# A change to a kernel

A Trainium2 kernel in Tile. Each change is traced through the code before it is run; then its result is given, and at the end why.

## The inputs

From the reference program:

~~~python
kernel_name = 'mk_macaron_d2_jaxref_r8_055f7f'
~~~

The reference program's inputs, by name, type and shape:

~~~text
L0_attn_x: float32 [4, 512, 128]
L0_attn_w_qkv: float32 [128, 384]
L0_attn_w_proj: float32 [128, 128]
L0_attn_b_proj: float32 [128]
L0_ffn_g1: float32 [128]
L0_ffn_Wq: float32 [128, 128]
L0_ffn_Wdkv: float32 [128, 64]
L0_ffn_Wuk: float32 [64, 128]
L0_ffn_Wuv: float32 [64, 128]
L0_ffn_Wo: float32 [128, 128]
L0_ffn_g2: float32 [128]
L0_ffn_gate_w: float32 [128, 8]
L0_ffn_w1: float32 [8, 128, 256]
L0_ffn_w2: float32 [8, 256, 128]
L1_attn_ln1_g: float32 [4, 128]
L1_attn_ln1_b: float32 [4, 128]
L1_attn_Wq: float32 [4, 128, 256]
L1_attn_bq: float32 [4, 256]
L1_attn_Wk: float32 [4, 128, 256]
L1_attn_bk: float32 [4, 256]
L1_attn_w_g: float32 [4, 256, 1]
L1_attn_Wp: float32 [4, 256, 256]
L1_attn_bp: float32 [4, 256]
L1_attn_Wf: float32 [4, 256, 128]
L1_attn_bf: float32 [4, 128]
L1_attn_ln2_g: float32 [4, 128]
L1_attn_ln2_b: float32 [4, 128]
L1_attn_W1: float32 [4, 128, 512]
L1_attn_b1: float32 [4, 512]
L1_attn_W2: float32 [4, 512, 128]
L1_attn_b2: float32 [4, 128]
L1_ffn_Wr: float32 [8, 128]
L1_ffn_Wqkv: float32 [8, 128, 384]
L1_ffn_Wo: float32 [8, 128, 128]
~~~

## The kernel

This version passes the check below. Parts that the changes do not touch are left out, as marked.

~~~python
from contextlib import ExitStack
import concourse.bass as bass
import concourse.tile as tile
from concourse import mybir
from concourse._compat import with_exitstack
from concourse.masks import make_causal_mask, make_identity
F32 = mybir.dt.float32
BF16 = mybir.dt.bfloat16
AF = mybir.ActivationFunctionType
ALU = mybir.AluOpType
AX = mybir.AxisListType
P = 128
B = 4
NC = 4
T = NC * P
NG = 4
NH = 16
HD = P // NH
GAP, LAG = 6, 2
NE = 8
FH = 2
KSEL = T // 8
NPAIR = NE // 2
DEPTH = 4
NROT = 64
HROT = NROT // 2
AT_T, AT_G, YG = P + NROT, P + NROT + 1, P + NROT + 1 + NE
NEG = -1.0e30
# ... lines 29 to 31 left out
def tile_macaron(ctx: ExitStack, tc: tile.TileContext, a: dict, out: bass.AP):
    nc = tc.nc
    const = ctx.enter_context(tc.tile_pool(name="const", bufs=1))
    small = ctx.enter_context(tc.tile_pool(name="small", bufs=4))
    psum = [
        ctx.enter_context(tc.tile_pool(name=f"ps{i}", bufs=1, space=bass.MemoryType.PSUM)) for i in range(8)
    ]
    free, clock = [0.0] * 8, [0.0]
    def bank(hold=1.6):
        i = min(range(8), key=lambda i: free[i])
        free[i] = max(free[i], clock[0]) + hold
        return psum[i].tile([P, T], F32, tag="bank", name="bank")
    def bank_kept():
        i = min(range(8), key=lambda i: free[i])
        free[i] = float("inf")
        def give():
            free[i] = clock[0] + 1.0
        return psum[i].tile([P, T], F32, tag="bank", name="sum"), give
    X = const.tile([P, B, NC, P], F32, name="X")
    Y = const.tile([P, B, NC, P], F32, name="Y")
    for b in range(B):
        nc.sync.dma_start(X[:, b], a["x"][b].rearrange("(c p) d -> p c d", p=P))
    def load(name, shape, src, eng=nc.scalar):
        t = const.tile(shape, F32, name=f"sb_{name}")
        eng.dma_start(t, src)
        return t
# ... lines 58 to 66 left out
    ident = const.tile([P, P], F32, name="ident")
    make_identity(nc, ident)
    ident_h = const.tile([P, P], BF16, name="ident_h")
    nc.vector.tensor_copy(ident_h, ident)
    causal = const.tile([P, T], F32, name="causal")
    nc.gpsimd.memset(causal, 0.0)
    make_causal_mask(nc, causal[:, T - P : T], mask_val=NEG)
    paired = const.tile([P, P], BF16, name="paired")
    make_causal_mask(nc, paired, mask_val=NEG)
    nc.gpsimd.memset(paired[KSEL:P, 0:KSEL], NEG)
    mhalf = const.tile([P, 8], F32, name="mhalf")
    nc.gpsimd.memset(mhalf, -0.5)
    ones = const.tile([P, T], F32, name="ones")
    nc.gpsimd.memset(ones, 1.0)
    zeros = const.tile([4, T], F32, name="zeros")
    nc.gpsimd.memset(zeros, 0.0)
    before = const.tile([P, NE, NE], F32, name="before")
# ... lines 84 to 92 left out
    slots = const.tile([P, KSEL], F32, name="slots")
    nc.gpsimd.iota(
        slots, pattern=[[1, KSEL]], base=1, channel_multiplier=0, allow_small_or_imprecise_dtypes=True
    )
    places = const.tile([P, T], F32, name="places")
# ... lines 98 to 100 left out
    mine = const.tile([P, NPAIR, NE], F32, name="mine")
    nc.gpsimd.memset(mine, 0.0)
    for r in range(NPAIR):
        for i in range(2):
            nc.gpsimd.memset(mine[i * KSEL : (i + 1) * KSEL, r, 2 * r + i : 2 * r + i + 1], 1.0)
    def in_turn(runs):
        t = 0
        while runs:
            for start, run in list(runs):
                if start <= t and next(run, 0) == 0:
                    runs.remove((start, run))
            t += 1
    def rsqrt(src, n):
        r = small.tile([P, 8], F32, name="r")
        nc.gpsimd.tensor_tensor(r[:, 0:n], src, mhalf[:, 0:n], op=ALU.pow)
        return r
    def moments(src, mv=None):
        mv = small.tile([P, NC, 2], F32, name="mv")
        for _ in moments_steps(src, mv):
            pass
        return mv
    def moments_steps(src, mv):
        st = small.tile([P, NC, 6], F32, name="st")
        for c in range(NC):
            nc.vector.bn_stats(st[:, c, :], src[:, c, :])
            if c == 1:
                yield
        for c in range(NC):
            nc.vector.bn_aggr(mv[:, c, :], st[:, c, :])
    def ln_stats(src, eps):
        mv = moments(src)
        v = small.tile([P, NC], F32, name="v")
        nc.gpsimd.tensor_scalar(v, mv[:, :, 1], eps, None, ALU.add)
        return mv, rsqrt(v, NC)
    def ln_apply(dst, src, stats):
        mv, r = stats
        for c in range(NC):
            nc.vector.tensor_scalar(
                dst[:, c, :], src[:, c, :], mv[:, c, 0:1], r[:, c : c + 1], ALU.subtract, ALU.mult
            )
    def layernorm(dst, src, eps):
        ln_apply(dst, src, ln_stats(src, eps))
    def transposed(src):
        ps = bank()
        for c in range(NC):
            nc.tensor.transpose(ps[:, c * P : (c + 1) * P], src[:, c, :], ident)
        return ps
    def by_chunk(ps):
        return ps.rearrange("p (c d) -> p c d", d=P)
    a_wq = a_wk = a_wv = a_wo = a_bo = m_wr = m_wqkv = m_wo = l_cols = l_rows = None
    def load_attention():
        nonlocal a_wq, a_wk, a_wv, a_wo, a_bo
        a_wq = load("a_wq", [P, P], a["a_wq"], nc.sync)
        a_wk = load("a_wk", [P, P], a["a_wk"], nc.sync)
        a_wv = load("a_wv", [P, P], a["a_wv"], nc.sync)
        a_wo = load("a_wo", [P, P], a["a_wo"], nc.sync)
        a_bo = load("a_bo", [P, P], a["a_bo"].partition_broadcast(P), nc.sync)
    def load_later():
        nonlocal m_wr, m_wqkv, m_wo, l_cols, l_rows
        m_wr = load("m_wr", [P, NE], a["m_wr"], nc.scalar)
        m_wqkv = load("m_wqkv", [P, NE, 3 * P], a["m_wqkv"].rearrange("e i j -> i e j"), nc.scalar)
        m_wo = load("m_wo", [P, NE, P], a["m_wo"].rearrange("e j i -> j e i"), nc.scalar)
        l_cols = load("l_cols", [P, DEPTH, COL_N], a["l_cols"], nc.scalar)
        l_rows = load("l_rows", [P, DEPTH, ROW_N], a["l_rows"].partition_broadcast(P), nc.scalar)
    def first_layer():
        with (
            tc.tile_pool(name="wp", bufs=2) as wp,
            tc.tile_pool(name="heads", bufs=1) as hp,
            tc.tile_pool(name="scratch", bufs=2, space=bass.MemoryType.DRAM) as dp,
        ):
            qAs = [hp.tile([P, NG, T], F32, name=f"qA{i}") for i in range(2)]
            kAs = [hp.tile([P, NG, T], F32, name=f"kA{i}") for i in range(2)]
            vAs = [hp.tile([P, NC, NH, 32], F32, name=f"vA{i}") for i in range(2)]
            for i in range(2):
                nc.vector.memset(qAs[i], 0.0)
                nc.gpsimd.memset(kAs[i][P - 32 : P], 0.0)
            for vA in vAs:
                nc.gpsimd.memset(vA, 0.0)
                split = vA.rearrange("p c (u s) k -> p (c u) s k", s=2)
                for i in range(2):
                    nc.gpsimd.memset(split[:, :, i, 16 * i + HD : 16 * i + 2 * HD], 1.0)
            mixed = set()
            def by_columns(ps, w, rhs, start=True, stop=True):
                for j in range(w.shape[-1] // 32):
                    nc.tensor.matmul(
                        ps[32 * j : 32 * j + 32, :],
                        lhsT=w[:, 32 * j : 32 * j + 32],
                        rhs=rhs,
                        start=start,
                        stop=stop,
                        skip_group_check=True,
                    )
            class Task:
                def __init__(self, part, b, k):
                    self.part, self.b, self.k = part, b, k
                    self.causal = part != "full"
                    if self.causal:
                        self.units = []
                        for g in range(0, NG, 2):
                            for pieces in ([(g, 3)], [(g, 2), (g, 0)], [(g, 1), (g + 1, 1)], [(g + 1, 2), (g + 1, 0)], [(g + 1, 3)]):
                                at, unit = 0, []
                                for h, c in pieces:
                                    unit.append((h, c, at, (c + 1) * P))
                                    at += (c + 1) * P
                                self.units.append(unit)
                    else:
                        self.units = [[(g, c, 0, T)] for g in range(NG) for c in range(NC)]
                    self.last = {g: n for n, unit in enumerate(self.units) for g, _, _, _ in unit}
                    i = k % 2
                    self.qA, self.kA, self.vA = qAs[i], kAs[i], vAs[i]
                    self.ready = False
                def prepare(self):
                    b = self.b
                    while self.part == "full" and (0, b) not in mixed:
                        yield
                    h = wp.tile([P, NC, P], F32, name="h")
                    hT = wp.tile([P, T], F32, name="hT", bufs=1)
                    mv = small.tile([P, NC, 2], F32, name="mv")
                    yield from moments_steps(X[:, b], mv)
                    var = mv[:, :, 1]
                    v = small.tile([P, 2 * NC], F32, name="v2")
                    nc.gpsimd.tensor_scalar(v[:, 0:NC], var, 1e-5, None, ALU.add)
                    if self.causal:
                        nc.gpsimd.tensor_scalar(v[:, NC : 2 * NC], var, 1.0 + 1e-6, 1e-11, ALU.mult, ALU.add)
                    n = 2 * NC if self.causal else NC
                    r = rsqrt(v[:, 0:n], n)
                    yield
                    eng = nc.gpsimd if self.k else nc.vector
                    for c in range(NC):
                        at = n - NC + c
                        eng.tensor_scalar(
                            h[:, c, :], X[:, b, c, :], mv[:, c, 0:1], r[:, at : at + 1], ALU.subtract, ALU.mult
                        )
                    yield
                    if self.part == "full":
                        nc.gpsimd.tensor_tensor(
                            X[:, b], X[:, b], a_bo.unsqueeze(1).to_broadcast([P, NC, P]), op=ALU.add
                        )
                        nc.scalar.copy(hT, transposed(h))
                        yield
                        wq, wk, self.wv, src = a_wq, a_wk, a_wv, hT
                    else:
# ... lines 243 to 250 left out
                        src = wp.tile([64, T], F32, name="cT", bufs=1)
# ... lines 252 to 257 left out
                    self.qC = wp.tile([P, T], F32, name="qC", bufs=1)
# ... lines 259 to 262 left out
                    self.kC = wp.tile([P, T], F32, name="kC", bufs=1)
                    nc.scalar.copy(self.kC, ps)
                    self.ready = True
                def spread(self, g, second=None):
                    q, k = nc.sync, second or nc.sync
                    wide = [4, NG, T]
                    if self.k > 1:
                        q.dma_start(self.qA[HD : P : 32, g, :], zeros[0:4, :])
                    for j in range(4):
                        r0 = 32 * j
                        q.dma_start(self.qA[r0 : r0 + HD, g, :], self.qC[r0 + HD * g : r0 + HD * g + HD, :])
                    k.dma_start(self.kA[0 : P - HD * g, g, :], self.kC[HD * g : P, :])
                    if g == NG - 1:
                        k.dma_start(self.kA[HD : P : 32, :, :], ones[0:4, :].unsqueeze(1).to_broadcast(wide))
                def values(self):
                    pv = bank()
                    for c in range(NC):
                        nc.tensor.matmul(
                            pv[:, c * P : (c + 1) * P],
                            lhsT=self.src[:, c * P : (c + 1) * P],
                            rhs=self.wv,
                            start=True,
                            stop=True,
                        )
                    dst = self.vA.rearrange("p c (u s) k -> p (c u) s k", s=2)
                    heads = pv.rearrange("p (u s d) -> p u s d", s=2, d=HD)
                    for i in range(2):
                        nc.scalar.copy(dst[:, :, i, 16 * i : 16 * i + HD], heads[:, :, i, :])
# ... lines 291 to 303 left out
                def divided(self, half, oU):
                    if half == 0:
                        self.o = wp.tile([P, NC, P], F32, name="o")
                    ps = transposed(oU.rearrange("p (c q) -> p c q", q=P))
                    both = ps.rearrange("p (a s k d) -> p a s k d", s=2, k=2, d=HD)
                    r = small.tile([P, NC * 4, 2], F32, name="rt")
# ... lines 310 to 316 left out
                def finish(self, half, oU):
# ... lines 318 to 322 left out
                    oT = wp.tile([P, T], F32, name="oT", bufs=1)
# ... lines 324 to 337 left out
            def step_background():
                if background:
                    clock[0] += 0.4
                    if next(background[0], 0) == 0:
                        background.pop(0)
                for run in list(beside):
                    if next(run, 0) == 0:
                        beside.remove(run)
            class Mixture:
                def __init__(self, task, tT, gates):
                    self.task, self.tT, self.gates = task, tT, gates
                    self.e, self.done, self.spread = 0, 0, {}
                    for e in range(3):
                        self.load(e)
                def load(self, e):
                    self.spread[e] = wp.tile([P, T], F32, name="spread", bufs=4)
                    nc.sync.dma_start(self.spread[e], self.gates[e].partition_broadcast(P))
                def hidden(self):
# ... lines 356 to 360 left out
                    th = wp.tile([P, T], F32, name="th")
                    nc.scalar.activation(th, ph, AF.Tanh, scale=0.5)
                    hid = wp.tile([P, T], F32, name="hid", bufs=5)
                    made.append((self, hid, halves[0]))
                    v = wp.tile([P, T], F32, name="v")
# ... lines 366 to 369 left out
                def combined(self, hid):
                    e, f = divmod(self.done, FH)
                    self.done += 1
                    if self.done == 1:
                        self.acc, self.give = bank_kept()
                    clock[0] += 0.85
                    last = self.done == FH * NE
                    by_columns(self.acc, f_w2[:, e, f, :], hid, self.done == 1, last)
                    if last:
                        beside.append(self.blend())
                def blend(self):
                    b = self.task.b
                    aT = wp.tile([P, T], F32, name="aT", bufs=1)
                    nc.scalar.copy(aT, self.acc)
                    self.give()
                    yield
                    ps = transposed(aT.rearrange("p (c q) -> p c q", q=P))
                    nc.vector.tensor_tensor(X[:, b], by_chunk(ps), X[:, b], ALU.add)
                    mixed.add((self.task.k // (2 * B), b))
            def one_hidden():
                if mixing:
                    mixing[0].hidden()
                    if mixing[0].e == FH * NE:
                        mixing.pop(0)
            def one_combined():
                if made and halves[0] - made[0][2] >= 3:
                    m, hid, _ = made.pop(0)
                    m.combined(hid)
            def attention(loads):
                units = [(t, unit) for t in tasks for unit in t.units]
                nm, es, acc, later = {}, {}, {}, []
                def first(t, c, w):
                    return T - w, NC - 1 - c if t.causal else c
# ... lines 403 to 415 left out
                def reduce_max(n, j, ps):
                    t, unit = units[n]
                    for g, c, at, w in unit:
                        if (t, g) not in nm:
                            nm[t, g] = small.tile([P, NC * 4], F32, name="nm")
                        dst = nm[t, g][:, 4 * c + j : 4 * c + j + 1]
                        src = ps[:, at : at + w]
                        if t.causal:
                            junk = wp.tile([P, T], F32, name="junk", bufs=1)
# ... lines 425 to 429 left out
                def place_maxima(t, g):
                    ps = bank()
                    nc.tensor.transpose(ps[0:16, 0:P], nm.pop((t, g)), ident)
                    mT = wp.tile([16, P], F32, name="mT")
                    nc.scalar.mul(mT, ps[0:16, 0:P], -1.0)
                    for c in range(NC):
                        nc.sync.dma_start(t.qA[HD : P : 32, g, c * P : (c + 1) * P], mT[4 * c : 4 * c + 4, :])
# ... lines 437 to 449 left out
                def exponent(n, j, ps):
                    if n not in es:
                        es[n] = wp.tile([P, 4, T], F32, name="e", bufs=3)
                    nc.scalar.activation(es[n][:, j, :], ps, AF.Exp)
                def mask(n, j):
                    for _, _, at, _ in units[n][1]:
                        e = es[n][:, j : j + 2, at : at + P]
                        nc.gpsimd.affine_select(
                            out=e,
                            in_=e,
                            pattern=[[0, 2], [1, P]],
                            compare_op=ALU.is_ge,
                            fill=0.0,
                            base=0,
                            channel_multiplier=-1,
                        )
                def products(n, part):
# ... lines 467 to 490 left out
                    if last:
                        oU = wp.tile([P, T], F32, name="oU")
# ... lines 493 to 535 left out
            def gates(task):
                b = task.b
                mv = small.tile([P, NC, 2], F32, name="mv")
                yield from moments_steps(Y[:, b], mv)
                v = small.tile([P, NC], F32, name="v")
# ... lines 541 to 545 left out
                h = wp.tile([P, NC, P], F32, name="h")
# ... lines 547 to 551 left out
                tT = wp.tile([P, T], F32, name="tT")
                nc.scalar.activation(tT, transposed(h), AF.Copy, scale=f_cols[:, 1:2])
                yield
                pl = bank()
                for c in range(NC):
                    nc.tensor.matmul(
                        pl[:, c * NE : (c + 1) * NE],
                        lhsT=tT[:, c * P : (c + 1) * P],
                        rhs=f_gate,
# ... lines 561 to 563 left out
                lg = wp.tile([P, NC, NE], F32, name="lg")
                nc.vector.tensor_copy(lg, pl[:, 0 : NC * NE].rearrange("p (c e) -> p c e", e=NE))
                mine = lg.unsqueeze(3).to_broadcast([P, NC, NE, NE])
                theirs = lg.unsqueeze(2).to_broadcast([P, NC, NE, NE])
                more = wp.tile([P, NC, NE, NE], F32, name="more", bufs=1)
                same = wp.tile([P, NC, NE, NE], F32, name="same", bufs=1)
# ... lines 570 to 572 left out
                nc.gpsimd.tensor_tensor(
                    same.rearrange("p c e f -> p c (e f)"),
                    same.rearrange("p c e f -> p c (e f)"),
                    before.rearrange("p e f -> p (e f)").unsqueeze(1).to_broadcast([P, NC, NE * NE]),
                    op=ALU.mult,
                )
                nc.gpsimd.tensor_tensor(more, more, same, op=ALU.add)
                top = wp.tile([P, NC], F32, name="top")
                nc.vector.tensor_reduce(top, lg, axis=AX.X, op=ALU.max)
                nc.vector.tensor_tensor(lg, lg, top.unsqueeze(2).to_broadcast([P, NC, NE]), ALU.subtract)
                yield
                yield
                rank = wp.tile([P, NC, NE], F32, name="rank")
                nc.vector.tensor_reduce(rank, more, axis=AX.X, op=ALU.add)
                ex = wp.tile([P, NC, NE], F32, name="ex")
                nc.scalar.activation(ex, lg, AF.Exp)
                yield
                yield
                comb = wp.tile([P, NC, NE], F32, name="comb")
                nc.vector.scalar_tensor_tensor(comb, rank, 1.5, ex, ALU.is_lt, ALU.mult)
                s = wp.tile([P, NC], F32, name="s")
                nc.vector.tensor_reduce(s, comb, axis=AX.X, op=ALU.add)
                nc.vector.tensor_scalar(s, s, 4.0, None, ALU.mult)
                rs = wp.tile([P, NC], F32, name="rs")
                nc.vector.reciprocal(rs, s)
                nc.vector.tensor_tensor(comb, comb, rs.unsqueeze(2).to_broadcast([P, NC, NE]), ALU.mult)
                yield
                ps = bank()
                for c in range(NC):
                    nc.tensor.transpose(ps[0:NE, c * P : (c + 1) * P], comb[:, c, :], ident)
                cT = wp.tile([NE, T], F32, name="gT")
                nc.scalar.copy(cT, ps[0:NE, :])
                away = dp.tile([NE, T], F32, name="away")
                nc.sync.dma_start(away, cT)
                mixing.append(Mixture(task, tT, away))
            parts = ["latent", "full", "latent"]
            tasks = [Task(part, b, B * i + b) for i, part in enumerate(parts) for b in range(B)]
            for t, before_t in zip(tasks, [None] + tasks):
                t.start = before_t.start + len(before_t.units) if before_t else 0
            for _ in tasks[0].prepare():
                pass
            for g in range(NG):
                tasks[0].spread(g, nc.scalar)
            tasks[0].values()
            attention({4: load_attention, 16: load_later})
            while background or beside or mixing or made:
                halves[0] += 1
                one_hidden()
                one_combined()
                step_background()
    def chosen_attention():
        with tc.tile_pool(name="moa", bufs=2) as wp, tc.tile_pool(name="top", bufs=1) as tp:
            m_yg = [tp.tile([P, NC, YG], F32, name=f"m_yg{b}") for b in range(B)]
            pl = bank()
            for b in range(B):
                yg = m_yg[b]
                nc.sync.dma_start(yg[:, :, P:AT_G], a["m_trig"].rearrange("(c p) j -> p c j", p=P))
                layernorm(yg[:, :, 0:P], X[:, b], 1e-5)
                yT = wp.tile([P, T], F32, name="yT")
                nc.scalar.copy(yT, transposed(yg[:, :, 0:P]))
                for c in range(NC):
                    at = c * 32 + b * NE
                    nc.tensor.matmul(
                        pl[:, at : at + NE], lhsT=yT[:, c * P : (c + 1) * P], rhs=m_wr, start=True, stop=True
                    )
            n = NC * 32
            ez = tp.tile([P, n], F32, name="ez")
            nc.scalar.activation(ez, pl[:, 0:n], AF.Abs)
            nc.scalar.activation(ez, ez, AF.Exp, scale=-1.0)
            gates = tp.tile([P, NC, 32], F32, name="gates")
            flat = gates.rearrange("p c r -> p (c r)")
            nc.vector.scalar_tensor_tensor(flat, pl[:, 0:n], 0.0, ez, ALU.is_ge, ALU.max)
            nc.vector.tensor_scalar(ez, ez, 1.0, None, ALU.add)
            nc.vector.reciprocal(ez, ez)
            nc.vector.tensor_tensor(flat, flat, ez, ALU.mult)
            pr = bank()
            for c in range(NC):
                nc.tensor.transpose(pr[0:32, c * P : (c + 1) * P], gates[:, c, :], ident)
            left = tp.tile([32, T], F32, name="sg")
            nc.vector.tensor_copy(left, pr[0:32, :])
            for b in range(B):
                nc.gpsimd.tensor_copy(m_yg[b][:, :, AT_G : AT_G + NE], gates[:, :, b * NE : (b + 1) * NE])
            for i in range(KSEL // 8):
                m8 = tp.tile([32, 8], F32, name="m8", bufs=2)
                nc.vector.max(m8, left)
                nxt = tp.tile([32, T], F32, name="left", bufs=2)
                nc.vector.match_replace(out=nxt, in_to_replace=m8, in_values=left, imm_value=-1.0)
                left = nxt
            sel = tp.tile([32, T], F32, name="sel")
            nc.vector.tensor_scalar(sel, left, 0.0, None, ALU.is_lt)
            slot = tp.tile([32, T], F32, name="slot")
            nc.vector.tensor_tensor_scan(slot, ones[0:32, :], sel, 0.0, ALU.mult, ALU.add)
            nc.vector.tensor_tensor(slot, slot, sel, ALU.mult)
            pt = bank()
            for c in range(NC):
                nc.tensor.transpose(pt[:, c * 32 : (c + 1) * 32], slot[:, c * P : (c + 1) * P], ident[0:32, 0:32])
            byt = tp.tile([P, NC, 32], F32, name="byt")
            nc.vector.tensor_copy(byt, pt[:, 0:n].rearrange("p (c r) -> p c r", c=NC))
            def stream(b):
                pick = wp.tile([P, NC, NE, KSEL], F32, name="pick")
                for c in range(NC):
                    at = byt[:, c, b * NE : (b + 1) * NE].unsqueeze(2).to_broadcast([P, NE, KSEL])
                    nc.vector.tensor_tensor(
                        pick[:, c], at, slots.unsqueeze(1).to_broadcast([P, NE, KSEL]), ALU.is_equal
                    )
                yield
                xs = wp.tile([P, NPAIR, YG], F32, name="xs")
                for k in range(2):
                    ps = bank().rearrange("p (i n) -> p i n", i=2)
                    for i in range(2):
                        r = 2 * k + i
                        for c in range(NC):
                            nc.tensor.matmul(
                                ps[:, i, 0:YG],
                                lhsT=pick[:, c, 2 * r : 2 * r + 2, :].rearrange("p e s -> p (e s)"),
                                rhs=m_yg[b][:, c, :],
                                start=(c == 0),
                                stop=(c == NC - 1),
                            )
                    (nc.scalar.copy if k else nc.vector.tensor_copy)(xs[:, 2 * k : 2 * k + 2, :], ps[:, :, 0:YG])
                    yield
                xg = wp.tile([P, T], F32, name="xg")
                nc.scalar.copy(xg, transposed(xs[:, :, 0:P]))
                own = small.tile([P, NPAIR, NE], F32, name="own")
                nc.gpsimd.tensor_tensor(own, xs[:, :, AT_G : AT_G + NE], mine, op=ALU.mult)
                gate = small.tile([P, NPAIR], F32, name="gate")
                nc.vector.tensor_reduce(gate, own, axis=AX.X, op=ALU.add)
                yield
                qk = wp.tile([P, NPAIR, 2, P], F32, name="qk")
                v = wp.tile([P, NPAIR, P], F32, name="v")
                for r in range(NPAIR):
                    ps = bank()
                    for i in range(2):
                        e = 2 * r + i
                        nc.tensor.matmul(
                            ps[i * KSEL : (i + 1) * KSEL, 0 : 3 * P],
                            lhsT=xg[:, e * KSEL : (e + 1) * KSEL],
                            rhs=m_wqkv[:, e, :],
                            start=True,
# ... lines 712 to 714 left out
                    halves = both[:, :, 0:NROT].rearrange("p k (h n) -> p k h n", h=2)
                    cos = xs[:, r, P : P + HROT].unsqueeze(1).unsqueeze(1).to_broadcast([P, 2, 2, HROT])
                    sin = xs[:, r, P + HROT : P + NROT].unsqueeze(1).to_broadcast([P, 2, HROT])
                    turned = qk[:, r, :, 0:NROT].rearrange("p k (h n) -> p k h n", h=2)
                    nc.vector.tensor_tensor(turned, halves, cos, ALU.mult)
                    other = wp.tile([P, 2, 2, HROT], F32, name="other")
                    nc.vector.scalar_tensor_tensor(other[:, :, 0, :], halves[:, :, 1, :], -1.0, sin, ALU.mult, ALU.mult)
                    nc.vector.tensor_tensor(other[:, :, 1, :], halves[:, :, 0, :], sin, ALU.mult)
                    nc.scalar.copy(qk[:, r, :, NROT:P], both[:, :, NROT:P])
                    nc.scalar.copy(v[:, r, :], ps[:, 2 * P : 3 * P])
                    nc.gpsimd.tensor_tensor(turned, turned, other, op=ALU.add)
                    yield
                qT = wp.tile([P, T], F32, name="qT")
                nc.scalar.copy(qT, transposed(qk[:, :, 0, :]))
                kT = wp.tile([P, T], F32, name="kT")
                nc.vector.tensor_copy(kT, transposed(qk[:, :, 1, :]))
# ... lines 731 to 736 left out
                nm = small.tile([P, NPAIR], F32, name="nmp")
                nc.vector.tensor_reduce(nm, by_chunk(pscore), axis=AX.X, op=ALU.max, negate=True)
                nc.vector.tensor_scalar(nm, nm, P**-0.5, None, ALU.mult)
                total = small.tile([P, NPAIR], F32, name="totalp")
                e_ = wp.tile([P, NPAIR, P], F32, name="e_")
                for r in range(NPAIR):
                    nc.scalar.activation(
                        e_[:, r, :],
                        pscore[:, r * P : (r + 1) * P],
                        AF.Exp,
                        bias=nm[:, r : r + 1],
                        scale=P**-0.5,
                        accum_out=total[:, r : r + 1],
                    )
                rt = small.tile([P, NPAIR], F32, name="rtp")
                nc.vector.reciprocal(rt, total)
                back = wp.tile([P, NPAIR, T], F32, name="back")
                for r in range(NPAIR):
# ... lines 755 to 758 left out
                eT = wp.tile([P, NPAIR, P], F32, name="eT")
# ... lines 760 to 766 left out
                av = wp.tile([P, T], F32, name="av")
                nc.scalar.copy(av, pav)
                yield
                pw = bank()
                for e in range(NE):
                    r0 = (e % 2) * KSEL
                    nc.tensor.matmul(
                        pw[r0 : r0 + KSEL, (e // 2) * P : (e // 2 + 1) * P],
                        lhsT=av[:, e * KSEL : (e + 1) * KSEL],
                        rhs=m_wo[:, e, :],
                        start=True,
                        stop=True,
                    )
                xp = wp.tile([P, NPAIR, P], F32, name="xp")
                nc.vector.tensor_tensor(xp, by_chunk(pw), rt.unsqueeze(2).to_broadcast([P, NPAIR, P]), ALU.mult)
                yield
                po = bank()
# ... lines 784 to 786 left out
                            po[:, c * P : (c + 1) * P],
                            lhsT=back[:, r, c * P : (c + 1) * P],
                            rhs=xp[:, r, :],
                            start=(r == 0),
                            stop=(r == NPAIR - 1),
                        )
                    if c % 2 == 1:
                        yield
                nc.vector.scalar_tensor_tensor(X[:, b], by_chunk(po), 0.5, X[:, b], ALU.mult, ALU.add)
            in_turn([(4 * b, stream(b)) for b in range(B)])
    def additive_attention():
        A = 2 * P
        with tc.tile_pool(name="add", bufs=2) as wp, tc.tile_pool(name="one", bufs=1) as hp:
            fold = hp.tile([P, P], F32, name="fold")
            nc.gpsimd.affine_select(
                out=fold,
                in_=ident,
                pattern=[[0, P]],
                compare_op=ALU.is_ge,
                fill=-1.0,
                base=P - 2,
                channel_multiplier=-1,
            )
            hs = [hp.tile([P, NC, P], F32, name=f"hs{b}") for b in range(B)]
            for b in range(B):
                nc.gpsimd.memset(hs[b][:, :, P - 1 : P], 1.0)
            ready = {}
            def weights(i):
                cols = l_cols[:, i, :]
                wqk = wp.tile([P, 2 * A], F32, name="wqk")
                nc.sync.dma_start(wqk, a["l_wqk"][i])
                bqk = wp.tile([P, 2 * A], F32, name="bqk")
                nc.sync.dma_start(bqk, a["l_bqk"][i])
                wpT = wp.tile([P, 2, A], F32, name="wpT")
                nc.sync.dma_start(wpT, a["l_wpT"][i].rearrange("(h p) n -> p h n", p=P))
                wfg = wp.tile([P, 2, P + 1], F32, name="wfg")
                nc.sync.dma_start(wfg, a["l_wfg"][i].rearrange("(h p) n -> p h n", p=P))
                w1 = wp.tile([P, 4 * P], F32, name="w1")
                nc.sync.dma_start(w1, a["l_w1"][i])
                w2 = wp.tile([P, 4, P], F32, name="w2")
                nc.sync.dma_start(w2, a["l_w2"][i].rearrange("(h p) n -> p h n", p=P))
                for _ in range(3):
                    yield
                L = wp.tile([P, P], F32, name="L")
# ... lines 831 to 834 left out
                wpf = wp.tile([P, 2, P], F32, name="wpf")
                ps = bank()
                for f in range(2):
                    for k in range(2):
# ... lines 839 to 844 left out
                        )
                nc.scalar.copy(wpf, ps[:, 0:A].rearrange("p (f n) -> p f n", f=2))
                yield
                bpw = wp.tile([P, 2, P], F32, name="bpw")
# ... lines 849 to 854 left out
                wa = wp.tile([P, A + P + 1], F32, name="wa")
                nc.vector.tensor_tensor(wa[:, 0:A], ps[:, 0:A], bqk[:, 0:A], ALU.add)
                wk = wp.tile([P, A], F32, name="wk")
# ... lines 858 to 864 left out
                wT = wp.tile([P, 4, P], F32, name="wT")
                nc.scalar.copy(wT, by_chunk(ps))
                nc.vector.tensor_tensor(
                    wT[:, :, P - 1], wT[:, :, P - 1], cols[:, COL_BQK : COL_BQK + 4], ALU.add
# ... lines 869 to 880 left out
                crow = wp.tile([P, P], F32, name="crow")
                nc.vector.tensor_tensor(crow, ps[:, 0:P], l_rows[:, i, ROW_BF : ROW_BF + P], ALU.add)
                ready[i] = wa, wk, wT, wpf, crow, w1, w2
            def stream(b):
# ... lines 885 to 887 left out
                for i in range(DEPTH):
# ... lines 889 to 892 left out
                    v = small.tile([P, NC], F32, name="v")
# ... lines 894 to 907 left out
                    hT = wp.tile([P, T], F32, name=f"hT{b}", bufs=1)
                    nc.scalar.copy(hT, transposed(h))
                    yield
                    ss = small.tile([P, NC, 2], F32, name="ss")
                    pq = wp.tile([P, NC, P + 1], F32, name="pq")
                    for c in range(NC):
# ... lines 914 to 917 left out
                        for k, ps in enumerate((pa, pb)):
                            sq = wp.tile([P, A], F32, name="sq")
# ... lines 920 to 925 left out
                    al = small.tile([P, NC], F32, name="al")
                    nc.vector.scalar_tensor_tensor(al, pq[:, :, P], 16**-0.5, rqk[:, :, 0], ALU.mult, ALU.mult)
                    asq = small.tile([P, NC], F32, name="asq")
                    nc.vector.tensor_tensor(asq, al, al, ALU.mult)
                    w = small.tile([P, NC], F32, name="w")
# ... lines 931 to 943 left out
                    u = small.tile([P, 1], F32, name="u")
                    nc.vector.tensor_copy(u, pn[:, NC : NC + 1])
                    n2 = small.tile([P, 1], F32, name="n2")
# ... lines 947 to 955 left out
                    g = small.tile([P, 2], F32, name="g")
                    nc.vector.tensor_scalar(g, pg[:, 0:2], rn[:, 0:1], None, ALU.mult)
                    wg = wp.tile([P, 2, P], F32, name="wg")
# ... lines 959 to 964 left out
                    mk = wp.tile([P, P], F32, name="mk")
# ... lines 966 to 981 left out
                    yield
                    mv = moments(y)
                    v = small.tile([P, NC], F32, name="v")
                    nc.gpsimd.tensor_scalar(v, mv[:, :, 1], 1e-6, None, ALU.add)
                    r = rsqrt(v, NC)
                    yield
                    h2 = wp.tile([P, NC, P], F32, name="h2")
                    for c in range(NC):
                        nc.vector.tensor_scalar(
                            h2[:, c, :], y[:, c, :], mv[:, c, 0:1], r[:, c : c + 1], ALU.subtract, ALU.mult
                        )
                    nc.gpsimd.tensor_tensor(
                        y, y, l_rows[:, i, ROW_B2 : ROW_B2 + P].unsqueeze(1).to_broadcast([P, NC, P]), op=ALU.add
                    )
                    yield
                    h2T = wp.tile([P, T], F32, name="h2T")
                    nc.scalar.activation(
                        h2T,
                        transposed(h2),
                        AF.Identity,
                        scale=cols[:, COL_G2 : COL_G2 + 1],
                        bias=cols[:, COL_B2 : COL_B2 + 1],
                    )
                    yield
                    hid = wp.tile([P, 4, T], F32, name="hid")
# ... lines 1007 to 1016 left out
                                lhsT=hid[:, f, c * P : (c + 1) * P],
                                rhs=w2[:, f, :],
                                start=(f == 0),
                                stop=(f == 3),
                            )
                        if c % 2 == 1:
                            yield
                    nc.vector.tensor_tensor(y, by_chunk(pm), y, ALU.add)
                nc.gpsimd.tensor_tensor(X[:, b], X[:, b], y, op=ALU.add)
            for _ in weights(0):
                pass
            STEPS = 23
            runs = [(STEPS // B * b, stream(b)) for b in range(B)]
            runs += [(STEPS * (i - 1) + 15, weights(i)) for i in range(1, DEPTH)]
            in_turn(runs)
    first_layer()
    chosen_attention()
    additive_attention()
    chosen_attention()
    for b in range(B):
        nc.sync.dma_start(out[b].rearrange("(c p) d -> p c d", p=P), X[:, b])
def _layout(np, inputs):
    f32 = np.float32
    def get(name):
        return np.asarray(inputs[name])
    d = {"x": get("L0_attn_x")}
    d["f_cols"] = np.stack([get("L0_ffn_g1"), get("L0_ffn_g2")], axis=1)
    d["f_wq"] = get("L0_ffn_Wq")
    d["f_wdkv"] = get("L0_ffn_Wdkv")
    d["f_wuk"] = get("L0_ffn_Wuk")
    d["f_wuv"] = get("L0_ffn_Wuv")
    d["f_wo"] = get("L0_ffn_Wo")
    d["f_gate"] = get("L0_ffn_gate_w")
    d["f_w1"] = get("L0_ffn_w1")
    d["f_w2"] = get("L0_ffn_w2")
    w = get("L0_attn_w_qkv")
    d["a_wq"] = w[:, 0:P]
    d["a_wk"] = w[:, P : 2 * P]
    d["a_wv"] = w[:, 2 * P : 3 * P]
    d["a_wo"] = get("L0_attn_w_proj")
    d["a_bo"] = get("L0_attn_b_proj")
    d["m_wr"] = get("L1_ffn_Wr").T
    d["m_wqkv"] = get("L1_ffn_Wqkv")
    half = NROT // 2
    d["m_wo"] = get("L1_ffn_Wo")
    freq = (f32(1.0) / f32(10000.0) ** (np.arange(half, dtype=f32) * f32(2.0) / f32(NROT))).astype(f32)
    ang = np.arange(T, dtype=f32)[:, None] * freq
    sin, cos = np.sin(ang), np.cos(ang)
    d["m_trig"] = np.concatenate([cos, sin, np.arange(T, dtype=f32)[:, None]], axis=1)
    d["l_wqk"] = np.concatenate([get("L1_attn_Wq"), get("L1_attn_Wk")], axis=2)
    bqk = np.concatenate([get("L1_attn_bq"), get("L1_attn_bk")], axis=1)
    d["l_bqk"] = np.zeros((DEPTH, P, 4 * P), f32)
    d["l_bqk"][:, P - 1, :] = bqk
    d["l_wpT"] = get("L1_attn_Wp").transpose(0, 2, 1)
    d["l_wfg"] = np.concatenate([get("L1_attn_Wf"), get("L1_attn_w_g")], axis=2)
    d["l_w1"] = get("L1_attn_W1")
    d["l_w2"] = get("L1_attn_W2")
    d["l_rows"] = np.concatenate(
        [get(f"L1_attn_{n}").reshape(DEPTH, -1) for n in ("bf", "b2")], axis=1
    )
    cols = [get(f"L1_attn_{n}")[:, None, :] for n in ("ln1_g", "ln1_b", "ln2_g", "ln2_b")]
    cols += [get("L1_attn_bp").reshape(DEPTH, 2, P), get("L1_attn_b1").reshape(DEPTH, 4, P), bqk.reshape(DEPTH, 4, P)]
    d["l_cols"] = np.concatenate(cols, axis=1).transpose(2, 0, 1)
    return {n: np.ascontiguousarray(v, dtype=f32) for n, v in d.items()}
def kernel(**inputs):
    import numpy as np
    import concourse.bacc as bacc
    from concourse.bass_utils import run_bass_kernel_spmd
    nc = bacc.Bacc("TRN2", target_bir_lowering=False, num_devices=1)
    arrays, aps = {}, {}
    for name, v in _layout(np, inputs).items():
        arrays[f"in_{name}_dram"] = v
        aps[name] = nc.dram_tensor(f"in_{name}_dram", v.shape, mybir.dt.from_np(v.dtype), kind="ExternalInput").ap()
    out = nc.dram_tensor("out_0_dram", (B, T, P), F32, kind="ExternalOutput").ap()
    with tile.TileContext(nc) as tc:
        tile_macaron(tc, aps, out)
    r = run_bass_kernel_spmd(nc, [arrays], core_ids=[0])
    return r.results[0]["out_0_dram"]
~~~

## The check

Each version is built for the chip and then run in the instruction-level simulator with its race detector on. The run must end, and the outputs must be finite and agree with the reference within bounds. A version can fail by a data race, a semaphore race, a deadlock, NaN or inf, wrong values, a read of memory that it has not written, or a refusal by the build. The simulator fills memory that was never written with NaN and refuses most reads of bytes that still belong to an earlier tile. Tile gives a tile its slot at its first write; tiles of one tag take their slots in the order in which the code first writes them, while other ready work may be reordered; a deadlock over slots is found when the kernel is built.

## Change 1, to the kernel above

~~~diff
--- before.py
+++ after.py
@@ -162,12 +162,13 @@
         m_wo = load("m_wo", [P, NE, P], a["m_wo"].rearrange("e j i -> j e i"), nc.scalar)
         l_cols = load("l_cols", [P, DEPTH, COL_N], a["l_cols"], nc.scalar)
         l_rows = load("l_rows", [P, DEPTH, ROW_N], a["l_rows"].partition_broadcast(P), nc.scalar)
-    def first_layer():
+    def first_layer(opened, picked):
         with (
             tc.tile_pool(name="wp", bufs=2) as wp,
-            tc.tile_pool(name="heads", bufs=1) as hp,
             tc.tile_pool(name="scratch", bufs=2, space=bass.MemoryType.DRAM) as dp,
+            ExitStack() as streaming,
         ):
+            hp = streaming.enter_context(tc.tile_pool(name="heads", bufs=1))
             qAs = [hp.tile([P, NG, T], F32, name=f"qA{i}") for i in range(2)]
             kAs = [hp.tile([P, NG, T], F32, name=f"kA{i}") for i in range(2)]
             vAs = [hp.tile([P, NC, NH, 32], F32, name=f"vA{i}") for i in range(2)]
@@ -615,63 +616,96 @@
                 tasks[0].spread(g, nc.scalar)
             tasks[0].values()
             attention({4: load_attention, 16: load_later})
+            streaming.close()
+            top = opened()
+            choosing = choice(list(range(B - 1)), lambda b: (1, b) in mixed, top, picked)
             while background or beside or mixing or made:
                 halves[0] += 1
                 one_hidden()
                 one_combined()
                 step_background()
-    def chosen_attention():
-        with tc.tile_pool(name="moa", bufs=2) as wp, tc.tile_pool(name="top", bufs=1) as tp:
-            m_yg = [tp.tile([P, NC, YG], F32, name=f"m_yg{b}") for b in range(B)]
-            pl = bank()
-            for b in range(B):
-                yg = m_yg[b]
-                nc.sync.dma_start(yg[:, :, P:AT_G], a["m_trig"].rearrange("(c p) j -> p c j", p=P))
-                layernorm(yg[:, :, 0:P], X[:, b], 1e-5)
-                yT = wp.tile([P, T], F32, name="yT")
-                nc.scalar.copy(yT, transposed(yg[:, :, 0:P]))
-                for c in range(NC):
-                    at = c * 32 + b * NE
-                    nc.tensor.matmul(
-                        pl[:, at : at + NE], lhsT=yT[:, c * P : (c + 1) * P], rhs=m_wr, start=True, stop=True
-                    )
-            n = NC * 32
-            ez = tp.tile([P, n], F32, name="ez")
-            nc.scalar.activation(ez, pl[:, 0:n], AF.Abs)
-            nc.scalar.activation(ez, ez, AF.Exp, scale=-1.0)
-            gates = tp.tile([P, NC, 32], F32, name="gates")
-            flat = gates.rearrange("p c r -> p (c r)")
-            nc.vector.scalar_tensor_tensor(flat, pl[:, 0:n], 0.0, ez, ALU.is_ge, ALU.max)
-            nc.vector.tensor_scalar(ez, ez, 1.0, None, ALU.add)
-            nc.vector.reciprocal(ez, ez)
-            nc.vector.tensor_tensor(flat, flat, ez, ALU.mult)
-            pr = bank()
+                next(choosing, 0)
+        return top, picked, choosing
+    def choice(batches, done, top, picked):
+        R = NE * len(batches)
+        n = NC * R
+        ygs = [top.tile([P, NC, YG], F32, name=f"m_yg{b}") for b in batches]
+        for yg in ygs:
+            nc.sync.dma_start(yg[:, :, P:AT_G], a["m_trig"].rearrange("(c p) j -> p c j", p=P))
+        pl = None
+        for i, b in enumerate(batches):
+            while not done(b):
+                yield
+            if pl is None:
+                pl, give = bank_kept()
+            yg = ygs[i]
+            mv = small.tile([P, NC, 2], F32, name="mv")
+            yield from moments_steps(X[:, b], mv)
+            v = small.tile([P, NC], F32, name="v")
+            nc.gpsimd.tensor_scalar(v, mv[:, :, 1], 1e-5, None, ALU.add)
+            r = rsqrt(v, NC)
+            yield
+            ln_apply(yg[:, :, 0:P], X[:, b], (mv, r))
+            yield
+            yield
+            yT = top.tile([P, T], F32, name=f"yT{len(batches)}", bufs=min(2, len(batches)))
+            nc.scalar.copy(yT, transposed(yg[:, :, 0:P]))
+            yield
             for c in range(NC):
-                nc.tensor.transpose(pr[0:32, c * P : (c + 1) * P], gates[:, c, :], ident)
-            left = tp.tile([32, T], F32, name="sg")
-            nc.vector.tensor_copy(left, pr[0:32, :])
-            for b in range(B):
-                nc.gpsimd.tensor_copy(m_yg[b][:, :, AT_G : AT_G + NE], gates[:, :, b * NE : (b + 1) * NE])
-            for i in range(KSEL // 8):
-                m8 = tp.tile([32, 8], F32, name="m8", bufs=2)
-                nc.vector.max(m8, left)
-                nxt = tp.tile([32, T], F32, name="left", bufs=2)
-                nc.vector.match_replace(out=nxt, in_to_replace=m8, in_values=left, imm_value=-1.0)
-                left = nxt
-            sel = tp.tile([32, T], F32, name="sel")
-            nc.vector.tensor_scalar(sel, left, 0.0, None, ALU.is_lt)
-            slot = tp.tile([32, T], F32, name="slot")
-            nc.vector.tensor_tensor_scan(slot, ones[0:32, :], sel, 0.0, ALU.mult, ALU.add)
-            nc.vector.tensor_tensor(slot, slot, sel, ALU.mult)
-            pt = bank()
-            for c in range(NC):
-                nc.tensor.transpose(pt[:, c * 32 : (c + 1) * 32], slot[:, c * P : (c + 1) * P], ident[0:32, 0:32])
-            byt = tp.tile([P, NC, 32], F32, name="byt")
-            nc.vector.tensor_copy(byt, pt[:, 0:n].rearrange("p (c r) -> p c r", c=NC))
+                at = c * R + i * NE
+                nc.tensor.matmul(
+                    pl[:, at : at + NE], lhsT=yT[:, c * P : (c + 1) * P], rhs=m_wr, start=True, stop=True
+                )
+        yield
+        g = len(batches)
+        ez = top.tile([P, n], F32, name=f"ez{g}")
+        nc.scalar.activation(ez, pl[:, 0:n], AF.Abs)
+        nc.scalar.activation(ez, ez, AF.Exp, scale=-1.0)
+        yield
+        gates = top.tile([P, NC, R], F32, name=f"gates{g}")
+        flat = gates.rearrange("p c r -> p (c r)")
+        nc.vector.scalar_tensor_tensor(flat, pl[:, 0:n], 0.0, ez, ALU.is_ge, ALU.max)
+        give()
+        nc.vector.tensor_scalar(ez, ez, 1.0, None, ALU.add)
+        nc.vector.reciprocal(ez, ez)
+        nc.vector.tensor_tensor(flat, flat, ez, ALU.mult)
+        yield
+        pr = bank()
+        for c in range(NC):
+            nc.tensor.transpose(pr[0:R, c * P : (c + 1) * P], gates[:, c, :], ident)
+        left = top.tile([R, T], F32, name=f"sg{g}")
+        nc.vector.tensor_copy(left, pr[0:R, :])
+        for i in range(len(batches)):
+            nc.gpsimd.tensor_copy(ygs[i][:, :, AT_G : AT_G + NE], gates[:, :, i * NE : (i + 1) * NE])
+        yield
+        for i in range(KSEL // 8):
+            m8 = top.tile([R, 8], F32, name=f"m8{g}", bufs=2)
+            nc.vector.max(m8, left)
+            nxt = top.tile([R, T], F32, name=f"left{g}", bufs=2)
+            nc.vector.match_replace(out=nxt, in_to_replace=m8, in_values=left, imm_value=-1.0)
+            left = nxt
+            yield
+        sel = top.tile([R, T], F32, name=f"sel{g}")
+        nc.vector.tensor_scalar(sel, left, 0.0, None, ALU.is_lt)
+        slot = top.tile([R, T], F32, name=f"slot{g}")
+        nc.vector.tensor_tensor_scan(slot, ones[0:R, :], sel, 0.0, ALU.mult, ALU.add)
+        yield
+        nc.vector.tensor_tensor(slot, slot, sel, ALU.mult)
+        yield
+        pt = bank()
+        for c in range(NC):
+            nc.tensor.transpose(pt[:, c * R : (c + 1) * R], slot[:, c * P : (c + 1) * P], ident[0:R, 0:R])
+        byt = top.tile([P, NC, R], F32, name=f"byt{g}")
+        nc.vector.tensor_copy(byt, pt[:, 0:n].rearrange("p (c r) -> p c r", c=NC))
+        for i, b in enumerate(batches):
+            picked[b] = ygs[i], byt[:, :, i * NE : (i + 1) * NE]
+    def chosen_attention(top, picked, choosing):
+        with tc.tile_pool(name="moa", bufs=2) as wp:
             def stream(b):
+                yg, byt = picked[b]
                 pick = wp.tile([P, NC, NE, KSEL], F32, name="pick")
                 for c in range(NC):
-                    at = byt[:, c, b * NE : (b + 1) * NE].unsqueeze(2).to_broadcast([P, NE, KSEL])
+                    at = byt[:, c, :].unsqueeze(2).to_broadcast([P, NE, KSEL])
                     nc.vector.tensor_tensor(
                         pick[:, c], at, slots.unsqueeze(1).to_broadcast([P, NE, KSEL]), ALU.is_equal
                     )
@@ -685,7 +719,7 @@
                             nc.tensor.matmul(
                                 ps[:, i, 0:YG],
                                 lhsT=pick[:, c, 2 * r : 2 * r + 2, :].rearrange("p e s -> p (e s)"),
-                                rhs=m_yg[b][:, c, :],
+                                rhs=yg[:, c, :],
                                 start=(c == 0),
                                 stop=(c == NC - 1),
                             )
@@ -793,8 +827,17 @@
                     if c % 2 == 1:
                         yield
                 nc.vector.scalar_tensor_tensor(X[:, b], by_chunk(po), 0.5, X[:, b], ALU.mult, ALU.add)
-            in_turn([(4 * b, stream(b)) for b in range(B)])
-    def additive_attention():
+            runs = [(0, choosing), (0, choice([B - 1], lambda b: True, top, picked))]
+            steps = [0] * B
+            def behind(b):
+                while b not in picked or (b > 0 and steps[b - 1] < 5):
+                    yield
+                for _ in stream(b):
+                    steps[b] += 1
+                    yield
+                steps[b] += 5
+            in_turn(runs + [(0, behind(b)) for b in range(B)])
+    def additive_attention(opened, picked):
         A = 2 * P
         with tc.tile_pool(name="add", bufs=2) as wp, tc.tile_pool(name="one", bufs=1) as hp:
             fold = hp.tile([P, P], F32, name="fold")
@@ -810,7 +853,7 @@
             hs = [hp.tile([P, NC, P], F32, name=f"hs{b}") for b in range(B)]
             for b in range(B):
                 nc.gpsimd.memset(hs[b][:, :, P - 1 : P], 1.0)
-            ready = {}
+            ready, finished = {}, set()
             def weights(i):
                 cols = l_cols[:, i, :]
                 wqk = wp.tile([P, 2 * A], F32, name="wqk")
@@ -1023,16 +1066,32 @@
                             yield
                     nc.vector.tensor_tensor(y, by_chunk(pm), y, ALU.add)
                 nc.gpsimd.tensor_tensor(X[:, b], X[:, b], y, op=ALU.add)
+                finished.add(b)
             for _ in weights(0):
                 pass
             STEPS = 23
             runs = [(STEPS // B * b, stream(b)) for b in range(B)]
             runs += [(STEPS * (i - 1) + 15, weights(i)) for i in range(1, DEPTH)]
-            in_turn(runs)
-    first_layer()
-    chosen_attention()
-    additive_attention()
-    chosen_attention()
+            top = opened()
+            choosing = choice(list(range(B - 1)), lambda b: b in finished, top, picked)
+            last = runs[B - 1][1]
+            ended = []
+            def to_the_end():
+                yield from last
+                ended.append(1)
+            def chosen_beside():
+                for _ in choosing:
+                    if ended:
+                        return
+                    yield
+            runs[B - 1] = (runs[B - 1][0], to_the_end())
+            in_turn(runs + [(STEPS * DEPTH, chosen_beside())])
+        return top, picked, choosing
+    for half in (first_layer, additive_attention):
+        with ExitStack() as until_chosen:
+            def opened():
+                return until_chosen.enter_context(tc.tile_pool(name="top", bufs=1, side="right"))
+            chosen_attention(*half(opened, {}))
     for b in range(B):
         nc.sync.dma_start(out[b].rearrange("(c p) d -> p c d", p=P), X[:, b])
 def _layout(np, inputs):
~~~

### Trace

1. The diff in order.
- `first_layer(opened, picked)`: pool `heads` enters an `ExitStack`, opened after `scratch`.
- After `attention(...)`: `streaming.close()`, `top = opened()`, generator `choosing` for batches 0 to 2, advanced once per turn of the tail loop.
- `choice`: the old selection as a generator; R = 24 or 8, tags suffixed `3` or `1`, `pl` from `bank_kept`.
- `chosen_attention`: takes `picked`; `behind(b)` gates each stream.
- `additive_attention`: a `finished` set, the pool opened late, `chosen_beside`, `to_the_end`.
- The tail loop opens `top` with `side="right"` and calls both halves.

2. Pool order. `heads` is now the last pool entered inside `wp` and `scratch`, and closes first. `top` is on the right side and exits in `until_chosen`, after `wp` has closed, so the two sides stay separately nested. Do the `heads` tiles have users after the close? `qA`, `kA` and `vA` serve `spread`, `values` and the attention units, which belong to `attention`. The printed leftovers (`blend`, `hidden`, `combined`, `divided`, `gates`) use no `heads` tile. Parts of `finish` are left out. No later user is printed.

3. Space in the first half. `heads` held qA 2×8192, kA 2×8192 and vA 2×8192 = 49152 bytes. `top` holds four `m_yg` of 4×201×4 = 3216, i.e. 12864; `yT3` 4096, `yT1` 2048; for R = 24: ez, gates and byt 3×384, sg, sel and slot 3×2048, left 4096, m8 64; for R = 8: 3×128 + 6144 + 4096 + 64. The sum is about 41150, below 49152, so the first half does not grow.

4. Space in the second half, where `top` sits beside `add` and `one`. Printed `add` tags: weights 18956×2 = 37912; hT 4×2048 = 8192; pq, sq, wg, mk, h2, h2T, hid 16912×2 = 33824. `one` is 8704. With `top` that is about 129800 plus constants and unseen tags. In the passing first half, printed `wp` tags come to about 90300 (e 24576, hid 10240, spread 8192, and others), and with `heads` 49152 to about 139500 over the same constants and `small`. The added load is thus some 9700 below a load that fits. A full total needs left-out lines; no overflow is shown.

5. Kept bank `pl`. `bank_kept` sets `free[i]` to infinity, so no `bank()` picks it. Reads are `AF.Abs` on `pl[:, 0:n]` and `scalar_tensor_tensor(flat, pl...)`; `give()` follows both. Columns `at = c * R + i * NE`: first 0:8, middle (c=1, i=2) 40:48, last (c=3, i=2) 88:96, n = 96. All are written once before the read. Each matmul starts and stops alone on disjoint columns, and the Trainium skill's PSUM page says `first_mm` clears bits and not data, so earlier columns survive. At the tail, `acc` and `pl` keep two banks and leave six. This closes.

6. Effect of `give()` when `clock` is stale. In the later phases the printed lines never advance `clock`, while `bank()` raises `free`. After `give()` one bank stands at clock + 1.0, far below the rest, and is picked repeatedly. Can this close a cycle? In the streams of `chosen_attention`, `po` is held over yields at c = 1 and c = 3. A second stream's tile in that bank then waits for `po`'s remaining matmuls and its `scalar_tensor_tensor`. Those need only `back`, `xp` and X[:, b] of their own stream, already produced, so they are ready work that can be scheduled ahead. Other printed uses in `choice` and `chosen_attention` (`xs`, `pw`, `pr`, `pt`, transposes) finish reading in the same step. The result is serialization, not a cycle, on the printed lines; the text around `pscore` and `pav` is partly left out.

7. When does batch b enter? First half: `(1, b) in mixed`. `mixed.add((self.task.k // (2 * B), b))` runs after the add into X; third-part tasks have k = 8 to 11, giving 1, and earlier ones give 0. So the LN reads the final X. Second half: `finished.add(b)` follows the last write of X. Batch 3 uses `lambda b: True`, but only inside `chosen_attention`, after the tail loop or `in_turn` has drained. Tile orders the writes and reads it has seen in code order. Closed.

8. Generator hand-over. `chosen_beside` starts at 92 and returns once `ended` is set. A `for` left by `return` does not close a generator that is still referenced, and `choosing` is returned. The item consumed is only a bare yield, so no work is lost. `runs[B - 1]` is index 3, stream 3, wrapped by `to_the_end`; the weights runs follow it. If `choosing` is already exhausted, `next(run, 0) == 0` removes it; bare yields return None, not 0.

9. `behind`: stream 0 needs `picked[0]`; stream 3 may have `picked[3]` early but needs `steps[2] >= 5`. Each stream counts its yields and adds 5 at its end, so the condition is met. `choosing` and the second choice advance every turn without waiting on streams. No build-time loop hangs.

10. Bytes and shapes. `yg` columns: 0:128 from `ln_apply`, 128:193 from `m_trig` (32+32+1 = 65), 193:201 from the gpsimd copy, all before `picked[b]` is set. `byt[:, :, i*NE:(i+1)*NE]` followed by `byt[:, c, :]` gives [P, 8], as before. Transposes: gates [128, 24] into `pr[0:24]`; slot [24, 128] with `ident[0:24, 0:24]` into 24 columns at c·24, the last 72:96. R = 8 works alike, n = 32. Gpsimd touches only SBUF there. `KSEL // 8` = 8 rounds alternate two `left` slots; round k+2 follows the reads of round k.

11. Names and `small`. `m_wr` is set by `load_later` during attention, before the tail loop; `gates` has its own local `top`. Tag `mv` has four slots; a late holder waits for another run's LN apply, which has its own inputs ready. `m_yg0` to `m_yg3` are distinct, and each half has a fresh pool, so bufs=1 tags are first written once per half.

12. Weighing. No fault follows from the printed lines. The riskiest new access is the PSUM reuse after `give()` with a stale clock, closed by `po`'s dependence on its own stream alone; next is second-half space, bounded by the larger first half. The forecast is a pass, with doubt for the unseen bank uses and tags.

Verdict before the run: it passes the check (chance of passing: 75 in 100).

### Result

The version passed the check. It also gave the right result on a Trainium2 chip.

## Why change 1 passed

A near version deadlocked:

~~~text
DeadlockException: Deadlock detected!
Tile bank_15077 (needed by I-15078, InstMatmult from kernel.py::721) is waiting for a slot of tag 'bank' (without tag= or offset=, a tile's tag is its name) of pool 'ps0' (bufs=1); all of that tag's slots are held by bank_15053.
Tile xs_15052 (needed by I-15062, InstTensorCopy from kernel.py::728) is waiting for a slot of tag 'xs' (without tag= or offset=, a tile's tag is its name) of pool 'moa' (bufs=2); all of that tag's slots are held by xs_15030, xs_15041.
[cut]
~~~

From that version to this one:

~~~diff
--- before.py
+++ after.py
@@ -703,6 +703,4 @@
         with tc.tile_pool(name="moa", bufs=2) as wp:
             def stream(b):
-                while b not in picked:
-                    yield
                 yg, byt = picked[b]
                 pick = wp.tile([P, NC, NE, KSEL], F32, name="pick")
@@ -831,5 +829,13 @@
                 nc.vector.scalar_tensor_tensor(X[:, b], by_chunk(po), 0.5, X[:, b], ALU.mult, ALU.add)
             runs = [(0, choosing), (0, choice([B - 1], lambda b: True, top, picked))]
-            in_turn(runs + [(4 * b, stream(b)) for b in range(B)])
+            steps = [0] * B
+            def behind(b):
+                while b not in picked or (b > 0 and steps[b - 1] < 5):
+                    yield
+                for _ in stream(b):
+                    steps[b] += 1
+                    yield
+                steps[b] += 5
+            in_turn(runs + [(0, behind(b)) for b in range(B)])
     def additive_attention(opened, picked):
         A = 2 * P
~~~

It could most easily have broken on the two `xs` slots of pool `moa` (bufs=2). `choice` sets `picked` for batches 0 to 2 at once. In the near version each stream waited inside itself with `while b not in picked`, so the offsets `4 * b` could expire during the wait and three streams ran in lockstep.

Its message fits: `xs_15030` and `xs_15041` hold both slots, and the copy I-15062 into the third, `xs_15052`, waits. Its PSUM source, likely `bank_15053`, therefore stays held, and `bank_15077` waits for it in `ps0`. By its id, that is likely the second stream's k=1 gather, without which that stream cannot release its `xs`. The message is cut, so the full cycle is likely, not shown.

Here `steps[b - 1] < 5` counts progress from the real start. An `xs` is first written in a stream's second segment and last read, for `cos` and `sin`, in its eighth by the printed yields. Stream 2 starts when stream 1 has at least 5 steps and stream 0 at least 9, and it first writes its `xs` one turn later, after stream 0's tenth segment. By the printed reads at most two `xs` are thus open in code order; a later read in left-out lines, such as those that fill `back`, is not counted. The check states that a slot is given at the first write; that it frees only after its holder's last reader is the reading that fits the message.

The trace in hindsight. The forecast was right, but by reasons that miss the real risk. Step 9 came nearest: it read `steps[2] >= 5` only as a loop that ends, and never asked what the five steps protect. Step 6 tested bank reuse and found "serialization, not a cycle"; that holds here, but the argument leaves out a copy that cannot start because its `xs` destination has no slot, which is the near version's message. The recounts hold: 41152 bytes for `top`, 129784 in step 4, start at 92. Steps 2, 4 and 6 leaned on left-out lines, and step 11 on a guess about `mv`; the pass settles their doubts over space, `heads` users and slots for the build, and the chip gave the right result.

To carry over. When interleaved streams gain a wait on a shared event, check that their start offsets still hold after it. Count how many can have a tile of each tag open at once against `bufs`, including the destination of each PSUM evacuation.
